# A change to a kernel

A Trainium2 kernel in raw Bass for eight cores. Each change is traced through the code before it is run; then its result is given, and at the end why.

## The inputs

From the reference program:

~~~python
kernel_name = 'mk_seq_preln_d1_jaxref_2048_fac5c6'
def setup_inputs(seed: int = 0):
    np.random.seed(seed)
    _w = jnp.asarray
    def _L0_attn_setup():
        import jax, jax.numpy as jnp
        import numpy as np
        B, S, E, H, G = (2, 2048, 2048, 16, 4)
        D = E // H
        key = jax.random.key(seed)
        ks = jax.random.split(key, 7)
        scale = 1.0 / np.sqrt(E)
        x = jax.random.normal(ks[0], (B, S, E), dtype=jnp.float32)
        Wq = jax.random.normal(ks[1], (H, E, D), dtype=jnp.float32) * scale
        bq = jax.random.normal(ks[2], (H, D), dtype=jnp.float32) * 0.02
        Wk = jax.random.normal(ks[3], (G, E, D), dtype=jnp.float32) * scale
        bk = jax.random.normal(ks[4], (G, D), dtype=jnp.float32) * 0.02
        Wv = jax.random.normal(ks[5], (G, E, D), dtype=jnp.float32) * scale
        bv = jax.random.normal(ks[6], (G, D), dtype=jnp.float32) * 0.02
        return {'x': x, 'Wq': Wq, 'bq': bq, 'Wk': Wk, 'bk': bk, 'Wv': Wv, 'bv': bv}
    _L0_attn_in = _L0_attn_setup()
    def _L0_ffn_setup():
        import jax, jax.numpy as jnp
        import numpy as np
        EPS = 1e-08
        def rms_norm(x, eps=EPS):
            mean = jnp.mean(x, axis=-1, keepdims=True)
            var = jnp.var(x, axis=-1, keepdims=True)
            return (x - mean) / jnp.sqrt(var + eps)
        def activation_quant(x):
            s = 127.0 / jnp.max(jnp.abs(x), axis=-1, keepdims=True)
            return jnp.clip(jnp.round(s * x), -128, 127) / s
        def ternary_matmul(x, w):
            return jnp.matmul(x, jnp.sign(w).T)
        key = jax.random.key(seed)
        k0, k1, k2, k3 = jax.random.split(key, 4)
        B, S, D, H = (4, 2048, 2048, 8192)
        x = jax.random.normal(k0, (B, S, D), dtype=jnp.float32)
        W_g = jax.random.normal(k1, (H, D), dtype=jnp.float32) * 0.01
        W_u = jax.random.normal(k2, (H, D), dtype=jnp.float32) * 0.01
        W_d = jax.random.normal(k3, (D, H), dtype=jnp.float32) * 0.01
        return {'x': x, 'W_g': W_g, 'W_u': W_u, 'W_d': W_d}
    _L0_ffn_in = _L0_ffn_setup()
    _d = {
        "L0_attn_x": _L0_attn_in["x"],
        "L0_attn_Wq": _L0_attn_in["Wq"],
        "L0_attn_bq": _L0_attn_in["bq"],
        "L0_attn_Wk": _L0_attn_in["Wk"],
        "L0_attn_bk": _L0_attn_in["bk"],
        "L0_attn_Wv": _L0_attn_in["Wv"],
        "L0_attn_bv": _L0_attn_in["bv"],
        "L0_ffn_W_g": _L0_ffn_in["W_g"],
        "L0_ffn_W_u": _L0_ffn_in["W_u"],
        "L0_ffn_W_d": _L0_ffn_in["W_d"],
    }
    _x0 = _d["L0_attn_x"]
    _d["L0_attn_x"] = jax.random.normal(jax.random.fold_in(jax.random.key(seed), 1), (4, 4096, 2048), dtype=_x0.dtype)
    del _x0
    return _d
~~~

## The kernel

This version passes the check below.

~~~python
import numpy as np
import ml_dtypes
import concourse.bass as bass
import concourse.mybir as mybir
from concourse.bass_utils import run_bass_kernel_spmd
F32 = mybir.dt.float32
BF16 = mybir.dt.bfloat16
AX = mybir.AxisListType.X
AF = mybir.ActivationFunctionType
ALU = mybir.AluOpType
BF16NP = ml_dtypes.bfloat16
MAGIC = float(1.5 * 2 ** 23)
EXPC = 16.0
RSQ = float(1.0 / np.sqrt(128.0))
EPS1 = 1e-5
EPS2 = 1e-8
NT = 32
NO = 16
EC = 16
H = 16
G = 4
E = 2048
HT = 64
FH = 8192
NGRP = 2
GT = NO // NGRP
TOK = GT * 128
NQ = 4
DTILE = HT // 4
PERGRP = 2 * HT + NQ * DTILE
NW = NGRP * PERGRP
NSTG = 3
NSG = 4
NETB = 6
NSL = 7
def build_program():
    nc = bass.Bass("TRN2", target_bir_lowering=False, dynamic_dma_scratch_size=8192)
    SEM = nc.alloc_semaphore
    d_x = nc.dram_tensor("x_tiles", [NT, 128, E], F32, kind="ExternalInput").ap()
    d_wq = nc.dram_tensor("wq_in", [EC, 128, H * 128], F32, kind="ExternalInput").ap()
    d_wkv = nc.dram_tensor("wkv_in", [EC, 128, 2 * G * 128], F32, kind="ExternalInput").ap()
    d_bq = nc.dram_tensor("bqT", [128, H], F32, kind="ExternalInput").ap()
    d_bk = nc.dram_tensor("bkT", [128, G], F32, kind="ExternalInput").ap()
    d_bv = nc.dram_tensor("bv_bcast", [128, G * 128], F32, kind="ExternalInput").ap()
    d_wg = nc.dram_tensor("w_g", [HT, 128, E], F32, kind="ExternalInput").ap()
    d_wu = nc.dram_tensor("w_u", [HT, 128, E], F32, kind="ExternalInput").ap()
    d_wd = nc.dram_tensor("w_d", [NQ * DTILE, 128, E], F32, kind="ExternalInput").ap()
    d_mask = nc.dram_tensor("mask_tab", [128, 1024], BF16, kind="ExternalInput").ap()
    d_identb = nc.dram_tensor("identb", [128, 128], BF16, kind="ExternalInput").ap()
    d_cst = nc.dram_tensor("cst", [128, 8], F32, kind="ExternalInput").ap()
    d_xln = nc.dram_tensor("xln_scr", [NO, 128, E], BF16).ap()
    d_x1 = nc.dram_tensor("x1_scr", [NO, 128, E], F32).ap()
    d_xq = nc.dram_tensor("xq_scr", [NO, 128, E], BF16).ap()
    d_out = nc.dram_tensor("out", [NO, 128, E], F32, kind="ExternalOutput").ap()
    S0 = (nc.sbuf_base + 31) // 32 * 32
    at = [S0]
    def const(name, shape, dt, size):
        t = nc.alloc_sbuf_tensor_at(name, shape, dt, offset=at[0])
        at[0] += (size + 31) // 32 * 32
        return t
    identb = const("identb_sb", [128, 128], BF16, 256)
    bqT = const("bqT_sb", [128, H], F32, 64)
    bkT = const("bkT_sb", [128, G], F32, 16)
    cst = const("cst_sb", [128, 8], F32, 32)
    stats = const("stats", [128, 24], F32, 96)
    st = const("st", [128, 32], F32, 128)
    qstats = const("qstats", [128, 24], F32, 96)
    qs = const("qs", [128, 16], F32, 64)
    rden = const("rden", [128, 4], F32, 16)
    W = S0 + 1536
    K = W + 65536
    V = K + 32768
    P = V + NT * G * 129 * 2
    assert at[0] <= W and P + 88064 <= nc.sbuf_usable_end
    def SB(name, cols, dt, off):
        return nc.alloc_sbuf_tensor_at(name, [128, cols], dt, offset=off)
    Wq = SB("Wq", EC * H * 128, BF16, W)
    Kt = [SB(f"Kt{g}", NT * 128, BF16, K + 8192 * g) for g in range(G)]
    Vt = SB("Vt", NT * G * 129, BF16, V)
    Wkv = SB("Wkv", EC * 1024, BF16, P)
    xst = [SB(f"xst{i}", E, F32, P + 32768 + 8192 * i) for i in range(3)]
    xtm = [SB(f"xln_tm{i}", E, BF16, P + 57344 + 4096 * i) for i in range(2)]
    xfm = [SB(f"xln_fm{i}", 2 * E, BF16, P + 65536 + 8192 * i) for i in range(2)]
    bvb = SB("bvb", G * 128, F32, P + 81920)
    msk = SB("msk", 1024, BF16, P + 83968)
    Q = [SB(f"Q{i}", H * 128, BF16, P + 4096 * i) for i in range(2)]
    etb = [SB(f"etb{i}", 1024, BF16, P + 8192 + 2048 * i) for i in range(NETB)]
    zt = SB("zt", E, F32, P + 20480)
    xqt = SB("xq_tm", E, BF16, P + 28672)
    xr = [SB(f"xr{i}", E, F32, P + 32768 + 8192 * i) for i in range(2)]
    xqf = [SB(f"xqf{i}", E, BF16, P + 49152 + 4096 * i) for i in range(2)]
    xlo = [SB(f"xlo{i}", E, BF16, P + 57344 + 4096 * i) for i in range(2)]
    xqT = SB("xqT", GT * E, BF16, W)
    stg = [SB(f"stg{i}", E, F32, W + 32768 + 8192 * i) for i in range(NSTG)]
    sg_at = [W + 57344, W + 61440, P + 65536, P + 69632]
    sg = [SB(f"sg{i}", E, BF16, sg_at[i]) for i in range(NSG)]
    pT = SB("pT", HT * TOK, BF16, K)
    gsb = [SB(f"g_sb{i}", TOK, BF16, P + 73728 + 2048 * i) for i in range(2)]
    x1s = [SB(f"x1s{i}", 512, F32, P + 73728 + 2048 * i) for i in range(NSL)]
    Wkv3 = Wkv[:].rearrange("p (c n) -> p c n", c=EC)
    Wq3 = Wq[:].rearrange("p (c n) -> p c n", c=EC)
    Vt4 = Vt[:].rearrange("p (t g d) -> p t g d", t=NT, g=G)
    xqT3 = xqT[:].rearrange("p (t n) -> p t n", t=GT)
    psum0 = (nc.psum_base, nc.psum_top)
    PS = nc.alloc_psum_tensor
    xtr = [PS(f"xtr{i}", [128, E], BF16) for i in range(2)]
    kvp = [PS(f"kvp{i}", [128, 512], F32) for i in range(4)]
    nc.psum_base, nc.psum_top = psum0
    s2 = [PS(f"s2_{i}", [128, 1024], F32) for i in range(2)]
    o_ps = PS("o_ps", [128, 1024], F32)
    qb = [PS(f"qb{i}", [128, 512], F32) for i in range(2)]
    nc.psum_base, nc.psum_top = psum0
    gps, ups = [], []
    for i in range(2):
        gps.append(PS(f"g_ps{i}", [128, TOK], F32))
        ups.append(PS(f"u_ps{i}", [128, TOK], F32))
    nc.psum_base, nc.psum_top = psum0
    dps = [PS(f"d_ps{i}", [128, 512], F32) for i in range(8)]
    def o_head(h):
        c = 512 * (h // 2) + 129 * (h % 2)
        return o_ps[:, c:c + 128], o_ps[:, c:c + 129]
    den = o_ps[:].rearrange("p (b c) -> p b c", b=2)[:, :, 0:258].rearrange(
        "p b (h d) -> p b h d", d=129)[:, :, :, 128:129]
    units = []
    for j in range(NO):
        for g in range(G):
            for i, kp in enumerate([0, j] + list(range(1, j)) if j else [0]):
                units.append((j, g, i, kp))
    NU = len(units)
    def u0(j, g):
        return 2 * j * (j + 1) + g * (j + 1)
    def ud(j, g):
        return u0(j, g) + min(j, 1)
    fill = [("q", 0, g) for g in range(G)]
    for j in range(NO):
        for g in range(G):
            if j + 1 < NO:
                fill.append(("q", j + 1, g))
            if g < 2 and j >= 2:
                fill.append(("x", j - 2, g))
    fill += [("x", j, half) for j in (NO - 2, NO - 1) for half in range(2)]
    nth = {f: m for m, f in enumerate(fill)}
    NF = len(fill)
    pieces = [("v", t, 0) for t in range(4)] + [("k", j, g) for j in range(2) for g in range(G)]
    for j in range(2, NT // 2):
        pieces += [("v", 2 * j, 0), ("v", 2 * j + 1, 0)] + [("k", j, g) for g in range(G)]
    pidx = {p: m for m, p in enumerate(pieces)}
    def atoms(j, i):
        n = j + 1
        return [a for a in range(4) if a * n // 4 == i]
    c_in = SEM("consts_loaded")
    ones_ok = SEM("ones_set")
    wv_in = [SEM(f"wv{i}_loaded") for i in range(4)]
    wk_in = SEM("wk_loaded")
    wq_in = SEM("wq_loaded")
    x_in = [SEM(f"xst{i}_loaded") for i in range(3)]
    bn_ok = SEM("bn_stats_done")
    mv_ok = SEM("mean_var_done")
    sd_ok = SEM("std_done")
    rs_ok = SEM("rstd_done")
    nm_ok = SEM("negmr_done")
    norm_ok = SEM("xln_tm_done")
    xtr_ok = SEM("xtr_done")
    fm_ok = SEM("xln_fm_done")
    kvp_ok = SEM("kv_piece_done")
    vev_ok = SEM("v_evicted")
    kev_ok = SEM("k_evicted")
    xln_out = [SEM(f"xln_fm{i}_stored") for i in range(2)]
    xlo_in = [SEM(f"xlo{i}_loaded") for i in range(2)]
    xr_in = [SEM(f"xr{i}_loaded") for i in range(2)]
    fil_ok = SEM("fill_done")
    fev_ok = SEM("fill_evicted")
    s_ok = SEM("scores_done")
    exp_ok = SEM("exp_done")
    mk_ok = SEM("masked")
    pv_ok = SEM("pv_done")
    rd_ok = SEM("rden_done")
    x1a_ok = SEM("x1_first_bank_done")
    x1_ok = SEM("x1_done")
    x1_out = [SEM(f"xr{i}_stored") for i in range(2)]
    bn2_ok = SEM("bn2_stats_done")
    mv2_ok = SEM("mean_var2_done")
    pool_ok = SEM("pool_step_done")
    z_ok = SEM("z_done")
    am_ok = SEM("absmax_done")
    ram_ok = SEM("absmax_recip_done")
    sc_ok = SEM("quant_scales_done")
    rnd_ok = SEM("z_rounded")
    xqt_ok = SEM("xq_tm_done")
    xq_out = [SEM(f"xqf{i}_stored") for i in range(2)]
    xqT_in = SEM("xqT_loaded")
    w_in = [SEM(f"stg{i}_loaded") for i in range(NSTG)]
    sg_ok = SEM("weights_signed")
    tile_ok = SEM("weight_tile_used")
    si_ok = SEM("silu_done")
    p_ok = SEM("p_done")
    d_ok = SEM("down_bank_done")
    ev_ok = SEM("out_slice_done")
    sl_in = [SEM(f"x1s{i}_loaded") for i in range(NSL)]
    o_out = [SEM(f"x1s{i}_stored") for i in range(NSL)]
    def used(n):
        grp, i = n // PERGRP, n % PERGRP
        return (PERGRP - NQ) * grp + i + 1 - max(0, i - 2 * HT + 1) // DTILE
    def w_src(n):
        i = n % PERGRP
        if i < 2 * HT:
            return (d_wg, d_wu)[i % 2][i // 2]
        return d_wd[i - 2 * HT]
    with nc.Block() as block:
        @block.sync
        def _(y):
            y.dma_start(out=xst[0][:], in_=d_x[0]).then_inc(x_in[0], 16)
            for sb_t, src in ((identb, d_identb), (bqT, d_bq), (bkT, d_bk), (cst, d_cst),
                              (bvb, d_bv), (msk, d_mask)):
                y.dma_start(out=sb_t[:], in_=src).then_inc(c_in, 16)
            for t in range(1, 3):
                y.dma_start(out=xst[t][:], in_=d_x[t]).then_inc(x_in[t], 16)
            for t in range(NT):
                if t + 3 < NT:
                    y.wait_ge(norm_ok, t + 1)
                    y.dma_start(out=xst[t % 3][:], in_=d_x[t + 3]).then_inc(x_in[t % 3], 16)
                if t % 2 == 0:
                    j = t // 2
                    y.wait_ge(fm_ok, t + 1)
                    y.dma_start(out=d_xln[j], in_=xfm[j % 2][:, 0:E]).then_inc(xln_out[j % 2], 16)
            def load_xlo(j):
                y.wait_ge(xln_out[j % 2], 16 * (j // 2 + 1))
                y.dma_start(out=xlo[j % 2][:], in_=d_xln[j]).then_inc(xlo_in[j % 2], 16)
            def load_w(n):
                if n >= NSTG:
                    y.wait_ge(sg_ok, n - NSTG + 1)
                y.dma_start(out=stg[n % NSTG][:], in_=w_src(n)).then_inc(w_in[n % NSTG], 16)
            def store_xqf(j):
                y.wait_ge(fev_ok, nth["x", j, 1] + 1)
                y.dma_start(out=d_xq[j], in_=xqf[j % 2][:]).then_inc(xq_out[j % 2], 16)
            def load_xqT(grp):
                y.wait_ge(xq_out[0], 16 * GT // 2 * (grp + 1))
                y.wait_ge(xq_out[1], 16 * GT // 2 * (grp + 1))
                y.dma_start(out=xqT3, in_=d_xq[GT * grp:GT * grp + GT].transpose([1, 0, 2])
                            ).then_inc(xqT_in, 16)
            y.wait_ge(xtr_ok, NT)
            load_xlo(0)
            load_xlo(1)
            y.wait_ge(norm_ok, NT)
            for j in range(2):
                y.dma_start(out=xr[j][:], in_=d_x[2 * j]).then_inc(xr_in[j], 16)
            for j in range(NO):
                if j + 2 < NO:
                    y.wait_ge(fil_ok, nth["q", j, 3] + 1)
                    load_xlo(j + 2)
                if j >= 2:
                    store_xqf(j - 2)
                if j == NO - 1:
                    load_w(3)
                y.wait_ge(x1_ok, G * (j + 1))
                y.dma_start(out=d_x1[j], in_=xr[j % 2][:]).then_inc(x1_out[j % 2], 16)
                if j + 2 < NO:
                    y.wait_ge(x1_out[j % 2], 16 * (j // 2 + 1))
                    y.wait_ge(z_ok, j + 1)
                    y.dma_start(out=xr[j % 2][:], in_=d_x[2 * (j + 2)]).then_inc(xr_in[j % 2], 16)
                if j == NO - 2:
                    y.wait_ge(fil_ok, nth["q", NO - 1, 3] + 1)
                    for n in range(NSTG):
                        load_w(n)
                    load_xqT(0)
            store_xqf(NO - 2)
            for n in range(4, 7):
                load_w(n)
            store_xqf(NO - 1)
            for n in range(7, NW):
                if n == 2 * HT + 8:
                    y.wait_ge(tile_ok, 2 * HT)
                    load_xqT(1)
                load_w(n)
        @block.gpsimd
        def _(gp):
            wkv = d_wkv.rearrange("c p n -> p c n")
            for i in range(4):
                gp.dma_start(out=Wkv3[:, 4 * i:4 * i + 4, 512:1024],
                             in_=wkv[:, 4 * i:4 * i + 4, 512:1024]).then_inc(wv_in[i], 16)
            for i in range(4):
                gp.dma_start(out=Wkv3[:, 4 * i:4 * i + 4, 0:512],
                             in_=wkv[:, 4 * i:4 * i + 4, 0:512]).then_inc(wk_in, 16)
            gp.memset(Vt4[:, :, :, 128:129], 1.0).then_inc(ones_ok, 1)
            for c in range(EC):
                gp.wait_ge(fm_ok, 4 + 3 * c // 2)
                gp.dma_start(out=Wq3[:, c, :], in_=d_wq[c]).then_inc(wq_in, 16)
            gp.wait_ge(c_in, 16 * 6)
            for j in range(NO):
                k = 7 * j
                gp.wait_ge(mv2_ok, j + 1)
                gp.tensor_tensor(qs[:, 2:3], qs[:, 1:2], cst[:, 1:2], ALU.add).then_inc(pool_ok, 1)
                gp.wait_ge(pool_ok, k + 1)
                gp.tensor_tensor(qs[:, 3:4], qs[:, 2:3], cst[:, 0:1], ALU.pow).then_inc(pool_ok, 1)
                gp.wait_ge(pool_ok, k + 2)
                gp.tensor_tensor(qs[:, 4:5], qs[:, 3:4], qs[:, 3:4], ALU.mult).then_inc(pool_ok, 1)
                gp.wait_ge(pool_ok, k + 3)
                gp.tensor_tensor(qs[:, 5:6], qs[:, 4:5], qs[:, 1:2], ALU.mult).then_inc(pool_ok, 1)
                gp.wait_ge(pool_ok, k + 4)
                gp.tensor_tensor(qs[:, 6:7], qs[:, 5:6], cst[:, 2:3], ALU.add).then_inc(pool_ok, 1)
                gp.wait_ge(pool_ok, k + 5)
                gp.tensor_tensor(qs[:, 7:8], qs[:, 6:7], cst[:, 0:1], ALU.pow).then_inc(pool_ok, 1)
                gp.wait_ge(pool_ok, k + 6)
                gp.tensor_tensor(qs[:, 8:9], qs[:, 3:4], qs[:, 7:8], ALU.mult).then_inc(pool_ok, 1)
            def load_slice(s):
                if s >= NSL:
                    gp.wait_ge(o_out[s % NSL], 16 * (s // NSL))
                grp, q, t = s // 32, s // 8 % 4, s % 8
                if s % 32 < NSL and s % NSL < 2:
                    gp.wait_ge(p_ok, HT * (grp + 1))
                gp.dma_start(out=x1s[s % NSL][:], in_=d_x1[GT * grp + t][:, 512 * q:512 * q + 512]
                             ).then_inc(sl_in[s % NSL], 16)
            def store_slice(s):
                grp, q, t = s // 32, s // 8 % 4, s % 8
                gp.wait_ge(ev_ok, s + 1)
                gp.dma_start(out=d_out[GT * grp + t][:, 512 * q:512 * q + 512], in_=x1s[s % NSL][:]
                             ).then_inc(o_out[s % NSL], 16)
            gp.wait_ge(x1_out[0], 16 * NO // 2)
            gp.wait_ge(x1_out[1], 16 * NO // 2)
            gp.wait_ge(mk_ok, G * NO)
            NS = NGRP * NQ * 8
            for grp in range(NGRP):
                for s in range(32 * grp, 32 * grp + NSL):
                    load_slice(s)
                for s in range(32 * grp, 32 * grp + 32):
                    store_slice(s)
                    if s >= 32 * grp + 1 and s - 1 + NSL < 32 * grp + 32:
                        load_slice(s - 1 + NSL)
            for i in range(NSL):
                gp.wait_ge(o_out[i], 16 * len(range(i, NS, NSL)))
        @block.vector
        def _(v):
            def bn(t):
                v.wait_ge(x_in[t % 3], 16 * (t // 3 + 1))
                for c in range(4):
                    i = v.bn_stats(stats[:, 6 * c:6 * c + 6], xst[t % 3][:, 512 * c:512 * c + 512])
                i.then_inc(bn_ok, 1)
                v.wait_ge(bn_ok, t + 1)
                v.bn_aggr(st[:, 8 * (t % 4):8 * (t % 4) + 2], stats[:]).then_inc(mv_ok, 1)
            def rstd(t):
                b = 8 * (t % 4)
                v.wait_ge(sd_ok, t + 1)
                v.reciprocal(st[:, b + 3:b + 4], st[:, b + 2:b + 3]).then_inc(rs_ok, 1)
                v.wait_ge(rs_ok, t + 1)
                v.tensor_scalar(st[:, b + 4:b + 5], st[:, b:b + 1], st[:, b + 3:b + 4], -1.0,
                                ALU.mult, ALU.mult).then_inc(nm_ok, 1)
            def fm(t):
                v.wait_ge(xtr_ok, t + 1)
                if t >= 4:
                    v.wait_ge(kvp_ok, pidx["k", t // 2 - 2, G - 1] + 1)
                    if t % 2 == 0:
                        v.wait_ge(xln_out[t // 2 % 2], 16 * (t // 4))
                v.tensor_copy(xfm[t // 2 % 2][:, E * (t % 2):E * (t % 2) + E], xtr[t % 2][:]
                              ).then_inc(fm_ok, 1)
            def vev(t):
                idx = pidx["v", t, 0]
                v.wait_ge(kvp_ok, idx + 1)
                v.tensor_tensor(Vt4[:, t, :, 0:128],
                                kvp[idx % 4][:].rearrange("p (g d) -> p g d", g=G),
                                bvb[:].rearrange("p (g d) -> p g d", g=G), ALU.add
                                ).then_inc(vev_ok, 1)
            for j in range(-2, NT // 2):
                for h in range(2):
                    if j >= 0:
                        if j == 0 and h == 0:
                            v.wait_ge(c_in, 16 * 6)
                            v.wait_ge(ones_ok, 1)
                        if j != 1:
                            vev(2 * j + h)
                        elif h == 0:
                            vev(2)
                            vev(3)
                    if 2 * j + 4 + h < NT:
                        bn(2 * j + 4 + h)
                    if 0 <= 2 * j + 2 + h < NT:
                        fm(2 * j + 2 + h)
                    if 2 * j + 4 + h < NT:
                        rstd(2 * j + 4 + h)
            def q_evict(j, g):
                m = nth["q", j, g]
                v.wait_ge(fil_ok, m + 1)
                v.tensor_tensor(Q[j % 2][:, 512 * g:512 * g + 512].rearrange("p (h q) -> p h q", h=4),
                                qb[m % 2][:].rearrange("p (h q) -> p h q", h=4),
                                bqT[:, 4 * g:4 * g + 4].unsqueeze(2).broadcast_to([128, 4, 128]),
                                ALU.add).then_inc(fev_ok, 1)
            def xq_evict(j, half):
                m = nth["x", j, half]
                v.wait_ge(fil_ok, m + 1)
                if j >= 2 and half == 0:
                    v.wait_ge(xq_out[j % 2], 16 * (j // 2))
                v.tensor_copy(xqf[j % 2][:, 1024 * half:1024 * half + 1024],
                              qb[m % 2][:].bitcast(BF16)).then_inc(fev_ok, 1)
            def mask(j, g):
                v.wait_ge(exp_ok, ud(j, g) + 1)
                e = etb[ud(j, g) % NETB]
                v.tensor_tensor(e[:], e[:], msk[:], ALU.mult).then_inc(mk_ok, 1)
            def x1(j, g):
                v.wait_ge(pv_ok, u0(j, g) + j + 1)
                v.reciprocal(rden[:].rearrange("p (b h d) -> p b h d", b=2, d=1), den).then_inc(rd_ok, 1)
                v.wait_ge(rd_ok, G * j + g + 1)
                if g == 0:
                    v.wait_ge(xr_in[j % 2], 16 * (j // 2 + 1))
                for h in range(4):
                    cs = slice(512 * g + 128 * h, 512 * g + 128 * h + 128)
                    i = v.scalar_tensor_tensor(xr[j % 2][:, cs], o_head(h)[0], rden[:, h:h + 1],
                                               xr[j % 2][:, cs], ALU.mult, ALU.add)
                    if h == 1:
                        i.then_inc(x1a_ok, 1)
                i.then_inc(x1_ok, 1)
            def quant(j, piece):
                x = xr[j % 2]
                if piece == 0:
                    v.wait_ge(x1_ok, G * (j + 1))
                    for c in range(4):
                        i = v.bn_stats(qstats[:, 6 * c:6 * c + 6], x[:, 512 * c:512 * c + 512])
                    i.then_inc(bn2_ok, 1)
                    v.wait_ge(bn2_ok, j + 1)
                    v.bn_aggr(qs[:, 0:2], qstats[:]).then_inc(mv2_ok, 1)
                elif piece == 1:
                    v.wait_ge(pool_ok, 7 * (j + 1))
                    v.tensor_scalar(zt[:], x[:], qs[:, 0:1], qs[:, 8:9],
                                    ALU.subtract, ALU.mult).then_inc(z_ok, 1)
                elif piece == 2:
                    v.wait_ge(z_ok, j + 1)
                    v.reduce_max(qs[:, 9:10], zt[:], axis=AX,
                                 apply_absolute_value=True).then_inc(am_ok, 1)
                    v.wait_ge(am_ok, j + 1)
                    v.reciprocal(qs[:, 10:11], qs[:, 9:10]).then_inc(ram_ok, 1)
                    v.tensor_scalar(qs[:, 12:13], qs[:, 9:10], float(1.0 / 127.0), None, ALU.mult)
                    v.wait_ge(ram_ok, j + 1)
                    v.tensor_scalar(qs[:, 11:12], qs[:, 10:11], 127.0, None,
                                    ALU.mult).then_inc(sc_ok, 1)
                else:
                    v.wait_ge(sc_ok, j + 1)
                    v.tensor_scalar(zt[:], zt[:], qs[:, 11:12], MAGIC,
                                    ALU.mult, ALU.add).then_inc(rnd_ok, 1)
                    v.wait_ge(rnd_ok, j + 1)
                    if j >= 1:
                        v.wait_ge(fil_ok, nth["x", j - 1, 1] + 1)
                    v.tensor_scalar(xqt[:], zt[:], MAGIC, qs[:, 12:13],
                                    ALU.subtract, ALU.mult).then_inc(xqt_ok, 1)
            for g in range(G):
                q_evict(0, g)
            for j in range(NO):
                for g in range(G):
                    mask(j, g)
                    if j >= 1:
                        quant(j - 1, g)
                    if j + 1 < NO:
                        q_evict(j + 1, g)
                    if g < 2 and j >= 2:
                        xq_evict(j - 2, g)
                    x1(j, g)
            for half in range(2):
                xq_evict(NO - 2, half)
            for piece in range(4):
                quant(NO - 1, piece)
            for half in range(2):
                xq_evict(NO - 1, half)
            for grp in range(NGRP):
                for ht in range(HT):
                    k, n = HT * grp + ht, PERGRP * grp + 2 * ht
                    v.wait_ge(tile_ok, used(n + 1))
                    v.wait_ge(si_ok, k + 1)
                    if k == 32:
                        for i in range(2):
                            v.wait_ge(x1_out[i], 16 * NO // 2)
                            v.wait_ge(xq_out[i], 16 * NO // 2)
                    v.tensor_tensor(pT[:, TOK * ht:TOK * ht + TOK], ups[ht % 2][:], gsb[ht % 2][:],
                                    ALU.mult).then_inc(p_ok, 1)
                for s in range(32 * grp, 32 * grp + 32):
                    v.wait_ge(d_ok, s + 1)
                    v.wait_ge(sl_in[s % NSL], 16 * (s // NSL + 1))
                    v.tensor_tensor(x1s[s % NSL][:], dps[s % 8][:], x1s[s % NSL][:],
                                    ALU.add).then_inc(ev_ok, 1)
        @block.scalar
        def _(s):
            def norm(t):
                b = 8 * (t % 4)
                s.wait_ge(mv_ok, t + 1)
                s.activation(st[:, b + 2:b + 3], st[:, b + 1:b + 2], AF.Sqrt,
                             bias=cst[:, 1:2]).then_inc(sd_ok, 1)
                s.wait_ge(nm_ok, t + 1)
                if t >= 2:
                    s.wait_ge(xtr_ok, t - 1)
                s.activation(xtm[t % 2][:], xst[t % 3][:], AF.Identity, bias=st[:, b + 4:b + 5],
                             scale=st[:, b + 3:b + 4]).then_inc(norm_ok, 1)
            def kev(j, g):
                idx = pidx["k", j, g]
                s.wait_ge(kvp_ok, idx + 1)
                s.activation(Kt[g][:, 256 * j:256 * j + 256], kvp[idx % 4][:, 0:256], AF.Identity,
                             bias=bkT[:, g:g + 1]).then_inc(kev_ok, 1)
            def sign(n):
                s.wait_ge(w_in[n % NSTG], 16 * (n // NSTG + 1))
                if n >= NSG:
                    grp, i = (n - NSG) // PERGRP, (n - NSG) % PERGRP - 2 * HT
                    if i >= 0 and i % DTILE == DTILE - 1:
                        s.wait_ge(d_ok, 32 * grp + 8 * (i // DTILE + 1))
                    else:
                        s.wait_ge(tile_ok, used(n - NSG))
                s.activation(sg[n % NSG][:], stg[n % NSTG][:], AF.Sign).then_inc(sg_ok, 1)
            s.wait_ge(c_in, 16 * 6)
            for j in range(-2, NT // 2):
                if 2 * j + 4 < NT:
                    norm(2 * j + 4)
                if j >= 0:
                    kev(j, 0)
                if 2 * j + 5 < NT:
                    norm(2 * j + 5)
                if j >= 0:
                    for g in range(1, G):
                        kev(j, g)
            for u, (j, g, i, kp) in enumerate(units):
                s.wait_ge(s_ok, u + 1)
                if u >= NETB:
                    s.wait_ge(pv_ok, u - NETB + 1)
                s.activation(etb[u % NETB][:], s2[u % 2][:], AF.Exp, bias=-EXPC,
                             scale=RSQ).then_inc(exp_ok, 1)
                if j == NO - 1 and i == j and g >= 1:
                    sign(g - 1)
            sign(3)
            for grp in range(NGRP):
                for ht in range(HT):
                    k, n = HT * grp + ht, PERGRP * grp + 2 * ht
                    s.wait_ge(tile_ok, used(n))
                    if k >= 2:
                        s.wait_ge(p_ok, k - 1)
                    if grp >= 1 and ht < 2:
                        s.wait_ge(o_out[ht], 16 * len(range(ht, 32 * grp, NSL)))
                    s.activation(gsb[ht % 2][:], gps[ht % 2][:], AF.Silu).then_inc(si_ok, 1)
                    sign(n + NSG)
                    sign(n + NSG + 1)
                for n in range(PERGRP * grp + 2 * HT + NSG, min(NW, PERGRP * (grp + 1) + NSG)):
                    sign(n)
        @block.tensor
        def _(te):
            def tr(t):
                te.wait_ge(norm_ok, t + 1)
                if t >= 2:
                    te.wait_ge(fm_ok, t - 1)
                for c in range(EC):
                    i = te.transpose(xtr[t % 2][:, 128 * c:128 * c + 128],
                                     xtm[t % 2][:, 128 * c:128 * c + 128], identb[:])
                i.then_inc(xtr_ok, 1)
            def piece_free(idx):
                if idx >= 4:
                    kind, t, g = pieces[idx - 4]
                    if kind == "v":
                        te.wait_ge(vev_ok, t + 1)
                    else:
                        te.wait_ge(kev_ok, G * t + g + 1)
            def v_piece(t):
                idx = pidx["v", t, 0]
                te.wait_ge(fm_ok, t + 1)
                piece_free(idx)
                for c in range(EC):
                    if t == 0 and c % 4 == 0:
                        te.wait_ge(wv_in[c // 4], 16)
                    o = E * (t % 2) + 128 * c
                    i = te.matmul(kvp[idx % 4][:], xfm[t // 2 % 2][:, o:o + 128],
                                  Wkv3[:, c, 512:1024], start=(c == 0), stop=(c == EC - 1))
                i.then_inc(kvp_ok, 1)
            def k_piece(j, g):
                idx = pidx["k", j, g]
                piece_free(idx)
                x2 = xfm[j % 2][:].rearrange("p (t n) -> p t n", t=2)
                for c in range(EC):
                    i = te.matmul(kvp[idx % 4][:, 0:256].rearrange("p (t n) -> p t n", t=2),
                                  Wkv3[:, c, 128 * g:128 * g + 128], x2[:, :, 128 * c:128 * c + 128],
                                  start=(c == 0), stop=(c == EC - 1))
                i.then_inc(kvp_ok, 1)
            te.wait_ge(c_in, 16 * 6)
            tr(0)
            tr(1)
            v_piece(0)
            v_piece(1)
            tr(2)
            v_piece(2)
            tr(3)
            v_piece(3)
            te.wait_ge(wk_in, 16 * 4)
            for j in range(2):
                for g in range(G):
                    k_piece(j, g)
                    if j == 0 and g % 2:
                        tr(4 + g // 2)
            for j in range(2, NT // 2):
                v_piece(2 * j)
                if 2 * j + 2 < NT:
                    tr(2 * j + 2)
                v_piece(2 * j + 1)
                k_piece(j, 0)
                if 2 * j + 3 < NT:
                    tr(2 * j + 3)
                for g in range(1, G):
                    k_piece(j, g)
            def bank_free(m):
                if m >= 2:
                    te.wait_ge(fev_ok, m - 1)
            def q_atom(j, g, a):
                m = nth["q", j, g]
                if a == 0:
                    bank_free(m)
                    te.wait_ge(xlo_in[j % 2], 16 * (j // 2 + 1))
                h = 4 * g + a
                for c in range(EC):
                    i = te.matmul(qb[m % 2][:, 128 * a:128 * a + 128], Wq3[:, c, 128 * h:128 * h + 128],
                                  xlo[j % 2][:, 128 * c:128 * c + 128],
                                  start=(c == 0), stop=(c == EC - 1))
                if a == 3:
                    i.then_inc(fil_ok, 1)
            def xq_tr(j, half):
                m = nth["x", j, half]
                te.wait_ge(xqt_ok, j + 1)
                bank_free(m)
                ps = qb[m % 2][:].bitcast(BF16)
                for c in range(8):
                    cc = 8 * half + c
                    i = te.transpose(ps[:, 128 * c:128 * c + 128],
                                     xqt[:, 128 * cc:128 * cc + 128], identb[:])
                i.then_inc(fil_ok, 1)
            def qk(u):
                j, g, i, kp = units[u]
                if i == 0:
                    te.wait_ge(fev_ok, nth["q", j, g] + 1)
                if u >= 2:
                    te.wait_ge(exp_ok, u - 1)
                for half in range(2):
                    kt = 2 * kp + half
                    ins = te.matmul(s2[u % 2][:, 512 * half:512 * half + 512],
                                    Kt[g][:, 128 * kt:128 * kt + 128],
                                    Q[j % 2][:, 512 * g:512 * g + 512], start=True, stop=True)
                ins.then_inc(s_ok, 1)
            def pv(u):
                j, g, i, kp = units[u]
                n = G * j + g
                te.wait_ge(exp_ok, u + 1)
                if u == ud(j, g):
                    te.wait_ge(mk_ok, n + 1)
                if i == 0 and n >= 1:
                    te.wait_ge(x1a_ok, n)
                for half in range(2):
                    kt = 2 * kp + half
                    for h in range(4):
                        if i == 0 and n >= 1 and half == 0 and h == 2:
                            te.wait_ge(x1_ok, n)
                        ins = te.matmul(o_head(h)[1],
                                        etb[u % NETB][:, 512 * half + 128 * h:512 * half + 128 * h + 128],
                                        Vt4[:, kt, g, :],
                                        start=(i == 0 and half == 0 and h % 2 == 0),
                                        stop=(i == j and half == 1 and h % 2 == 1))
                ins.then_inc(pv_ok, 1)
            te.wait_ge(vev_ok, NT)
            te.wait_ge(kev_ok, G * NT // 2)
            te.wait_ge(wq_in, 16 * EC)
            te.wait_ge(ones_ok, 1)
            for g in range(G):
                for a in range(4):
                    q_atom(0, g, a)
            qk(0)
            qk(1)
            for u, (j, g, i, kp) in enumerate(units):
                if j + 1 < NO:
                    for a in atoms(j, i):
                        q_atom(j + 1, g, a)
                if i == j and g < 2 and j >= 2:
                    xq_tr(j - 2, g)
                pv(u)
                if u + 2 < NU:
                    qk(u + 2)
            for half in range(2):
                xq_tr(NO - 2, half)
            def w_tile(n):
                te.wait_ge(sg_ok, n + 1)
                return sg[n % NSG]
            for grp in range(NGRP):
                te.wait_ge(xqT_in, 16 * (grp + 1))
                for ht in range(HT):
                    k = HT * grp + ht
                    if k == 1:
                        for half in range(2):
                            xq_tr(NO - 1, half)
                    for which, ps in enumerate((gps[ht % 2], ups[ht % 2])):
                        n = PERGRP * grp + 2 * ht + which
                        w = w_tile(n)
                        if ht >= 2:
                            te.wait_ge((si_ok, p_ok)[which], k - 1)
                        elif grp == 1:
                            te.wait_ge(ev_ok, 32 * grp - 6 + 4 * ht + 2 * which)
                        elif ht == 1 and which == 0:
                            te.wait_ge(x1_ok, G * NO)
                        elif ht == 1:
                            te.wait_ge(fev_ok, NF)
                        for hf in range(2):
                            for c in range(EC):
                                i = te.matmul(
                                    ps[:, 512 * hf:512 * hf + 512].rearrange("p (t n) -> p t n", t=4),
                                    w[:, 128 * c:128 * c + 128],
                                    xqT3[:, 4 * hf:4 * hf + 4, 128 * c:128 * c + 128],
                                    start=(c == 0), stop=(c == EC - 1))
                        i.then_inc(tile_ok, 1)
                for q in range(NQ):
                    for it in range(DTILE):
                        n = PERGRP * grp + 2 * HT + DTILE * q + it
                        w = w_tile(n)
                        if q == 0:
                            te.wait_ge(p_ok, HT * grp + min(HT, 4 * it + 4))
                        for t in range(8):
                            if it == 0 and q == 0:
                                te.wait_ge((si_ok, p_ok)[t // 2 % 2], HT * grp + HT - 1 + t // 4)
                            elif it == 0:
                                te.wait_ge(ev_ok, 32 * grp + 8 * (q - 1) + t + 1)
                            for cc in range(4):
                                hc = 4 * it + cc
                                i = te.matmul(dps[t][:], pT[:, TOK * hc + 128 * t:TOK * hc + 128 * t + 128],
                                              w[:, 512 * cc:512 * cc + 512],
                                              start=(it == 0 and cc == 0),
                                              stop=(it == DTILE - 1 and cc == 3))
                            if it == DTILE - 1:
                                i.then_inc(d_ok, 1)
                        if it < DTILE - 1:
                            i.then_inc(tile_ok, 1)
    return nc
def _prep_inputs(x_b, par, shared):
    m = dict(shared)
    x = x_b.reshape(NO, 2, 128, E)
    m["x_tiles"] = np.ascontiguousarray(x[:, ::-1] if par else x).reshape(NT, 128, E)
    tab = np.zeros((128, 2, 4, 128), dtype=BF16NP)
    tri = (np.arange(128)[:, None] <= np.arange(128)[None, :]).astype(BF16NP)
    tab[:, 0] = tri[:, None, :]
    tab[:, 1] = float(par)
    m["mask_tab"] = np.ascontiguousarray(tab.reshape(128, 1024))
    return m
def _shared(Wq, bq, Wk, bk, Wv, bv, Wg, Wu, Wd):
    m = {}
    m["wq_in"] = np.ascontiguousarray(
        Wq.reshape(H, EC, 128, 128).transpose(1, 2, 0, 3).reshape(EC, 128, H * 128))
    wkv = np.concatenate([Wk, Wv], axis=0)
    m["wkv_in"] = np.ascontiguousarray(
        wkv.reshape(2 * G, EC, 128, 128).transpose(1, 2, 0, 3).reshape(EC, 128, 2 * G * 128))
    m["bqT"] = np.ascontiguousarray(bq.T)
    m["bkT"] = np.ascontiguousarray(bk.T)
    m["bv_bcast"] = np.ascontiguousarray(np.broadcast_to(bv.reshape(1, G * 128), (128, G * 128)))
    for name, w in (("w_g", Wg), ("w_u", Wu)):
        m[name] = np.ascontiguousarray(
            w.reshape(HT, 128, EC, 128).transpose(0, 3, 2, 1).reshape(HT, 128, E))
    m["w_d"] = np.ascontiguousarray(
        Wd.reshape(NQ, 512, DTILE, 4, 128).transpose(0, 2, 4, 3, 1).reshape(NQ * DTILE, 128, E))
    m["identb"] = np.eye(128, dtype=BF16NP)
    cc = np.zeros((128, 8), dtype=np.float32)
    cc[:, 0] = -0.5
    cc[:, 1] = EPS1
    cc[:, 2] = EPS2
    m["cst"] = cc
    return m
def kernel(L0_attn_x, L0_attn_Wq, L0_attn_bq, L0_attn_Wk, L0_attn_bk,
           L0_attn_Wv, L0_attn_bv, L0_ffn_W_g, L0_ffn_W_u, L0_ffn_W_d):
    x = np.asarray(L0_attn_x, dtype=np.float32)
    B, S, _ = x.shape
    nc = build_program()
    shared = _shared(*[np.asarray(a, np.float32) for a in
                       (L0_attn_Wq, L0_attn_bq, L0_attn_Wk, L0_attn_bk, L0_attn_Wv, L0_attn_bv,
                        L0_ffn_W_g, L0_ffn_W_u, L0_ffn_W_d)])
    in_maps = [_prep_inputs(x[c // 2], c % 2, shared) for c in range(8)]
    res = run_bass_kernel_spmd(nc, in_maps, core_ids=list(range(8)))
    out = np.empty((B, S, E), dtype=np.float32)
    for c in range(8):
        b, par = c // 2, c % 2
        out[b].reshape(NT, 128, E)[par::2] = np.asarray(res.results[c]["out"]).reshape(NO, 128, E)
    return out
~~~

## The check

Each version is built for the chip and then run in the instruction-level simulator with its race detector on. The run must end, and the outputs must be finite and agree with the reference within bounds. A version can fail by a data race, a semaphore race, a deadlock, NaN or inf, wrong values, a read of memory that it has not written, or a refusal by the build. The simulator fills memory that was never written with NaN and refuses most reads of bytes that still belong to an earlier tile.

## Change 1, to the kernel above

~~~diff
--- before.py
+++ after.py
@@ -151,7 +151,7 @@
     c_in = SEM("consts_loaded")
     ones_ok = SEM("ones_set")
     wv_in = [SEM(f"wv{i}_loaded") for i in range(4)]
-    wk_in = SEM("wk_loaded")
+    wk_in = [SEM(f"wk{i}_loaded") for i in range(4)]
     wq_in = SEM("wq_loaded")
     x_in = [SEM(f"xst{i}_loaded") for i in range(3)]
     bn_ok = SEM("bn_stats_done")
@@ -218,6 +218,8 @@
             for t in range(NT):
                 if t + 3 < NT:
                     y.wait_ge(norm_ok, t + 1)
+                    if t == 1:
+                        y.wait_ge(wk_in[1], 16)
                     y.dma_start(out=xst[t % 3][:], in_=d_x[t + 3]).then_inc(x_in[t % 3], 16)
                 if t % 2 == 0:
                     j = t // 2
@@ -280,7 +282,7 @@
                              in_=wkv[:, 4 * i:4 * i + 4, 512:1024]).then_inc(wv_in[i], 16)
             for i in range(4):
                 gp.dma_start(out=Wkv3[:, 4 * i:4 * i + 4, 0:512],
-                             in_=wkv[:, 4 * i:4 * i + 4, 0:512]).then_inc(wk_in, 16)
+                             in_=wkv[:, 4 * i:4 * i + 4, 0:512]).then_inc(wk_in[i], 16)
             gp.memset(Vt4[:, :, :, 128:129], 1.0).then_inc(ones_ok, 1)
             for c in range(EC):
                 gp.wait_ge(fm_ok, 4 + 3 * c // 2)
@@ -310,22 +312,12 @@
                     gp.wait_ge(p_ok, HT * (grp + 1))
                 gp.dma_start(out=x1s[s % NSL][:], in_=d_x1[GT * grp + t][:, 512 * q:512 * q + 512]
                              ).then_inc(sl_in[s % NSL], 16)
-            def store_slice(s):
-                grp, q, t = s // 32, s // 8 % 4, s % 8
-                gp.wait_ge(ev_ok, s + 1)
-                gp.dma_start(out=d_out[GT * grp + t][:, 512 * q:512 * q + 512], in_=x1s[s % NSL][:]
-                             ).then_inc(o_out[s % NSL], 16)
             gp.wait_ge(x1_out[0], 16 * NO // 2)
             gp.wait_ge(x1_out[1], 16 * NO // 2)
             gp.wait_ge(mk_ok, G * NO)
             NS = NGRP * NQ * 8
-            for grp in range(NGRP):
-                for s in range(32 * grp, 32 * grp + NSL):
-                    load_slice(s)
-                for s in range(32 * grp, 32 * grp + 32):
-                    store_slice(s)
-                    if s >= 32 * grp + 1 and s - 1 + NSL < 32 * grp + 32:
-                        load_slice(s - 1 + NSL)
+            for s in range(NS):
+                load_slice(s)
             for i in range(NSL):
                 gp.wait_ge(o_out[i], 16 * len(range(i, NS, NSL)))
         @block.vector
@@ -370,9 +362,11 @@
                         elif h == 0:
                             vev(2)
                             vev(3)
+                    if j == 0:
+                        fm(2 + h)
                     if 2 * j + 4 + h < NT:
                         bn(2 * j + 4 + h)
-                    if 0 <= 2 * j + 2 + h < NT:
+                    if j != 0 and 0 <= 2 * j + 2 + h < NT:
                         fm(2 * j + 2 + h)
                     if 2 * j + 4 + h < NT:
                         rstd(2 * j + 4 + h)
@@ -499,6 +493,12 @@
                     else:
                         s.wait_ge(tile_ok, used(n - NSG))
                 s.activation(sg[n % NSG][:], stg[n % NSTG][:], AF.Sign).then_inc(sg_ok, 1)
+            def store_quarter(grp, q):
+                for t in range(8):
+                    n = 32 * grp + 8 * q + t
+                    s.wait_ge(ev_ok, n + 1)
+                    s.dma_start(out=d_out[GT * grp + t][:, 512 * q:512 * q + 512],
+                                in_=x1s[n % NSL][:]).then_inc(o_out[n % NSL], 16)
             s.wait_ge(c_in, 16 * 6)
             for j in range(-2, NT // 2):
                 if 2 * j + 4 < NT:
@@ -530,8 +530,13 @@
                     s.activation(gsb[ht % 2][:], gps[ht % 2][:], AF.Silu).then_inc(si_ok, 1)
                     sign(n + NSG)
                     sign(n + NSG + 1)
-                for n in range(PERGRP * grp + 2 * HT + NSG, min(NW, PERGRP * (grp + 1) + NSG)):
-                    sign(n)
+                for q in range(NQ):
+                    for it in range(DTILE):
+                        n = PERGRP * grp + 2 * HT + NSG + DTILE * q + it
+                        if n < NW:
+                            sign(n)
+                        if it == DTILE - 2:
+                            store_quarter(grp, q)
         @block.tensor
         def _(te):
             def tr(t):
@@ -578,7 +583,8 @@
             v_piece(2)
             tr(3)
             v_piece(3)
-            te.wait_ge(wk_in, 16 * 4)
+            for i in range(4):
+                te.wait_ge(wk_in[i], 16)
             for j in range(2):
                 for g in range(G):
                     k_piece(j, g)
@@ -660,14 +666,14 @@
             qk(0)
             qk(1)
             for u, (j, g, i, kp) in enumerate(units):
+                if u + 2 < NU:
+                    qk(u + 2)
                 if j + 1 < NO:
                     for a in atoms(j, i):
                         q_atom(j + 1, g, a)
                 if i == j and g < 2 and j >= 2:
                     xq_tr(j - 2, g)
                 pv(u)
-                if u + 2 < NU:
-                    qk(u + 2)
             for half in range(2):
                 xq_tr(NO - 2, half)
             def w_tile(n):
~~~

### Trace

1. Hunks in order.
- `wk_in` becomes four semaphores, one per Wk load. Sync gains `y.wait_ge(wk_in[1], 16)` at t=1, and TensorE waits for all four.
- `store_slice` leaves gpsimd. The loads become one loop `for s in range(NS)` over x1s, sl_in and o_out.
- On VectorE, `fm(2+h)` at j=0 moves ahead of `bn(4+h)` (xfm, xtr, stats).
- On ScalarE, `store_quarter` is added and called at `it == DTILE - 2` inside the sign loop (ev_ok, o_out, d_out).
- On TensorE, `qk(u + 2)` moves ahead of `q_atom`, `xq_tr` and `pv(u)` (s2, s_ok).

2. wk_in. Each semaphore gets one DMA of 16, and each wait asks for 16. TensorE waits for all four before `k_piece(0,0)`, so every byte of columns 0:512 is covered. Can the new sync wait block for ever? The Wk loads stand on gpsimd with no wait ahead of them, so no. Delaying x[4] delays bn(4), and nothing that feeds the Wk loads depends on that. Three more semaphores keep the total below the 256 on the core, of which some are reserved.

3. VectorE order, j=-1 to 1. Old h=0: vev(0), bn(4), fm(2), rstd(4). New: vev(0), fm(2), bn(4), rstd(4).
- Can fm(2) wait on something behind it? It needs xtr_ok 3. `tr(2)` needs norm_ok 3 and fm_ok 1, and it follows v_piece(0) and v_piece(1), which need fm_ok 2. fm(0), fm(1) and rstd(2) ran at j=-1, and x[2] is loaded at the start. It closes.
- h=1: fm(3) needs tr(3), which follows v_piece(2), which needs fm_ok 3; fm(2) has run. norm(3) needs rstd(3) from j=-1, and x[3] needs only norm_ok 1.
- bn(5) needs x[5]. Sync reaches it after x[4] and norm_ok 3, and the store between t=0 and t=2 asks only fm_ok 1.
- rstd(5) needs norm(5), which stands behind kev(0,0). k_piece(0,0) needs fm(3), vev(0) and Wk, all earlier.
- Does `if j != 0 and ...` drop or double an fm? At j=0 the range was fm(2), fm(3), exactly the two moved ones. Each fm runs once and fm_ok counts stay in order.
- stats: bn(5) overwrites it after rstd(4), whose sd_ok wait follows the bn_aggr(4) completion. st slot 0 at bn(4) was last read by norm(0), covered by x_in, which sync issued after norm_ok 2.

4. TensorE order. qk(u+2) writes `s2[u % 2]` after `exp_ok, u + 1`, so exp(u) has finished reading it. Banks of the other s2 hold unit u+1, so a concurrent exp(u+1) touches different banks.
- Can exp(u) depend on work now behind qk(u+2)? It needs s_ok u+1 (qk(u), issued two turns earlier) and pv_ok u-5, meaning pv(u-6). Both are earlier on TensorE.
- With i=0, qk(u+2) also needs `fev_ok` of its Q. First trips: u=0 and u=1 ask for q(0,2) and q(0,3), evicted at the head of VectorE. u=2 asks for q(1,0) (unit 4): its atoms ran at u=0, and its eviction follows mask(0,0) only.
- u=4 asks for q(1,1): atoms at u=1, eviction after x1(0,0), which needs pv(0). u=6 asks for q(1,2), after x1(0,1), and u=8 for q(1,3), after x1(0,2). All those pv ran.
- Later, q(j,g) is evicted in row j-1, at g, and asked for near the end of (j,g-1), or of (j-1,3) for g=0: never in the same group. At row 15, u+2 stops at NU.

5. Q overwrite: q_evict(j+1,g) replaces what qk(j-1,g) read. It waits fil_ok of atoms that follow those qk on TensorE; matmuls complete in program order by the Trainium skill's TensorE page, and moving qk forward only widens that. pv still has its exp_ok, mk_ok, x1a_ok and x1_ok waits. The row-15 `sign(g-1)` on ScalarE waits weights that sync loads after x1(14,3) and q(15,3), both finished before unit (15,1,15). No cycle there.

6. Slice loads. load(s) waits `o_out[s % NSL], 16 * (s // NSL)`, so load 7 waits store 0, and load 32 (slot 4) waits store 25 at 64. One load and one store per slot are ever outstanding, so no wait can be met by a different increment.
- gsb shares x1s[0] and x1s[1]. Loads 0 and 1 wait p_ok 64; loads 35 and 36 (slots 0 and 1, 3 and 4 mod 32) wait p_ok 128. May loads 32 to 34 run during group 1's gates? Slots 4 to 6 start at P+81920, beyond gsb, so yes without harm.
- Group 1's Silu waits o_out[0] and o_out[1] at 80: stores 0,7,14,21,28 and 1,8,15,22,29, five each, issued earlier on ScalarE.

7. Stores on ScalarE. The store reads x1s after `ev_ok, n + 1`; VectorE raises ev_ok on the add itself. The DMA page lists ACT as an HWDGE issuer, and x1s to d_out is a plain F32 copy.
- Does store_quarter(0,0) block the tile it needs? It comes after sign(146), so tiles up to 146 are signed; quarter 0 ends with tile 143. TensorE can raise d_ok 8 without more signing.
- ev 8 needs load 7, which needs store 0, issued after ev_ok 1 by the same loop. ev moves on, as do loads 8 to 14.
- q=1, it=0 on TensorE waits ev_ok 1 to 8, none of which need that tile. sign(147) then waits d_ok 8, already met.
- q=3: store_quarter(0,3) follows sign(194); quarter 3's last tile is 191. Group 1, q=3, has n=372 to 387; `if n < NW` stops at 383, and the store call is outside that test, so all 64 stores are issued.
- The signed sequence is 132 to 195, then 324 to 383, as the old ranges gave. Sync's weight loads follow sg_ok and need nothing else from a store.

8. End. gpsimd still waits every o_out for its full count, covering the ScalarE stores. `NS` is defined before its new loop, and `store_quarter` uses the engine argument `s` without shadowing it.

9. Weighing. No cycle, count mismatch or unordered access was found. The riskiest new access is the ScalarE store interleaved with signing; `s.wait_ge(ev_ok, n + 1)` orders its read, and the four-tile signing lead keeps it from starving TensorE. The slot reuse is closed by `gp.wait_ge(o_out[s % NSL], 16 * (s // NSL))`. The forecast is a pass.

Verdict before the run: it passes the check (chance of passing: 91 in 100).

### Result

The version passed the check. It also gave the right result on a Trainium2 chip.

## Why change 1 passed

A near version failed with a semaphore race:

~~~text
SemaphoreRace: SP (I-119) waits for semaphore $106 wk_loaded >= 32, which can be met by Pool (I-1140) (incremented it to 16), Pool (I-1141) (incremented it to 32) and also by Pool (I-1142) (incremented it to 48), Pool (I-1143) (incremented it to 64): on hardware the wait may pass after either.
~~~

From that version to this one:

~~~diff
--- before.py
+++ after.py
@@ -152,5 +152,5 @@
     ones_ok = SEM("ones_set")
     wv_in = [SEM(f"wv{i}_loaded") for i in range(4)]
-    wk_in = SEM("wk_loaded")
+    wk_in = [SEM(f"wk{i}_loaded") for i in range(4)]
     wq_in = SEM("wq_loaded")
     x_in = [SEM(f"xst{i}_loaded") for i in range(3)]
@@ -220,5 +220,5 @@
                     y.wait_ge(norm_ok, t + 1)
                     if t == 1:
-                        y.wait_ge(wk_in, 16 * 2)
+                        y.wait_ge(wk_in[1], 16)
                     y.dma_start(out=xst[t % 3][:], in_=d_x[t + 3]).then_inc(x_in[t % 3], 16)
                 if t % 2 == 0:
@@ -283,5 +283,5 @@
             for i in range(4):
                 gp.dma_start(out=Wkv3[:, 4 * i:4 * i + 4, 0:512],
-                             in_=wkv[:, 4 * i:4 * i + 4, 0:512]).then_inc(wk_in, 16)
+                             in_=wkv[:, 4 * i:4 * i + 4, 0:512]).then_inc(wk_in[i], 16)
             gp.memset(Vt4[:, :, :, 128:129], 1.0).then_inc(ones_ok, 1)
             for c in range(EC):
@@ -584,5 +584,6 @@
             tr(3)
             v_piece(3)
-            te.wait_ge(wk_in, 16 * 4)
+            for i in range(4):
+                te.wait_ge(wk_in[i], 16)
             for j in range(2):
                 for g in range(G):
~~~

The easiest place to break is the new pause on sync before `xst[1]` is refilled with `d_x[4]`. Pool queues four Wk loads with no wait between them, and sync asks for a point part-way through.

The near version raised one `wk_loaded` by 16 from each load and had SP wait for 32. The message says that count can be met by Pool I-1140 and I-1141, and also by I-1142 and I-1143. The rule comes from the message and from the Trainium skill's DMA page: DMAs in flight together finish independently, so a shared count short of their total does not say which have landed, and one semaphore per in-flight slot removes the doubt.

Here `.then_inc(wk_in[i], 16)` gives each load its own semaphore. `y.wait_ge(wk_in[1], 16)` can be met only by load 1 in full. TensorE waits for 16 on each of the four, which covers columns 0:512 before `k_piece(0, 0)`. The near version's `16 * 4` was the total of all increments, and the message does not name it.

SP reads no Wk bytes after this wait; it only holds back an x load. From the code, the near version's ambiguity would therefore likely change timing rather than data on a chip (not run).

The trace in hindsight. Step 2 decided it: "Each semaphore gets one DMA of 16, and each wait asks for 16", which is exactly the property the near version lacked. It did not spell out that a partial count on one semaphore shared by these unordered loads would race, and step 9 ranked the ScalarE store as the riskiest access instead.

The recounts hold: `sign(146)` before the first stores against last tile 143, o_out at 80 from five stores per slot, load 32 on slot 4 at 64, and q(1,1) asked for at u=4. The result settles the doubts about a cycle in the earlier `qk` and in the stores among the signs; the version passed and was right on the chip.

To carry over. When a wait is added for some of several DMAs in flight on one semaphore, check whether its count is less than the sum of all their increments; if so, any other DMA whose increment is ordered neither after the wait nor after the increments that the wait counts can meet it, and it needs a semaphore apart from the counted ones.
